# A change to a kernel

A Trainium2 kernel in raw Bass. Each change is traced through the code before it is run; then its result is given, and at the end why.

## The inputs

From the reference program:

~~~python
kernel_name = 'mk_adj_ffn_d1_adj_r2_843f15'
~~~

The reference program's inputs, by name, type and shape:

~~~text
x: float32 [128, 128, 384]
adj: float32 [128, 128, 128]
L0_gnn_Wq: float32 [384, 384]
L0_gnn_Wk: float32 [384, 384]
L0_gnn_Wv: float32 [384, 384]
L0_gnn_bv: float32 [384]
L0_gnn_Wo: float32 [384, 384]
L0_gnn_bo: float32 [384]
L0_ffn_Wqk: float32 [384, 768]
L0_ffn_bqk: float32 [768]
L0_ffn_Wv: float32 [3, 384, 128]
L0_ffn_bv: float32 [3, 128]
L0_ffn_conv_w: float32 [128, 1, 3]
L0_ffn_conv_b: float32 [128]
L0_ffn_glob: float32 [4, 128]
L0_ffn_pos_bias: float32 [64, 64]
L0_ffn_Wg1: float32 [384, 32]
L0_ffn_bg1: float32 [32]
L0_ffn_Wg2: float32 [32, 3]
L0_ffn_bg2: float32 [3]
L0_ffn_Wp: float32 [384, 384]
L0_ffn_bp: float32 [384]
~~~

## The kernel

This version passes the check below. Parts that the changes do not touch are left out, as marked.

~~~python
from contextlib import ExitStack
import concourse.bass as bass
from concourse import mybir
P = 128
ALU = mybir.AluOpType
ACT = mybir.ActivationFunctionType
AXX = mybir.AxisListType.X
F32 = mybir.dt.float32
F32R = mybir.dt.float32r
F16 = mybir.dt.float16
I32 = mybir.dt.int32
NB, T, C = 128, 128, 384
GB = 4
NG = NB // GB
KC = C // P
NH, HD = 12, 32
HPC = P // HD
# ... lines 18 to 24 stand in the diff
QK_SHIFT = 2.0 ** -13
EXP_BITS = 0x7F800000
EXP_ONE = 1 << 23
# ... lines 28 to 30 left out
A_SCALE = float(C) ** -0.5
B_SCALE = float(P) ** -0.5
MASKED = 1.0e30
A_RING, B_RING = 5, 3
EVAC = {"hT": "dve", "qk": "act", "v": "dve", "score": "dve", "turn": "act", "mix": "dve", "proj": "dve"}
# ... lines 36 to 74 stand in the diff
    "pe": """
        A.v.0 A.v.1 A.score.0.0 B.hT.0 B.hT.1 A.score.0.1 B.hT.2 A.score.0.2 A.score.1.0 A.v.2 A.v.3 A.score.1.1
        B.qk.0 B.qk.1 B.v.0 A.score.1.2 B.v.1 A.turn.0.0 B.qk.2 A.turn.0.1 A.turn.0.2 B.v.2 A.score.2.0
        A.score.2.1 A.score.2.2 B.qk.3 A.mix.0 A.turn.1.0 A.turn.1.1 B.qk.4 B.qk.5 A.score.3.0 B.v.3 A.score.3.1
        A.turn.1.2 A.proj.0 A.qk.0 A.mix.1 B.score.0 A.turn.2.0 A.qk.1 A.turn.2.1 A.turn.2.2 B.score.1
        A.score.3.2 A.qk.2 A.qk.3 A.proj.1 A.qk.4 A.qk.5 A.mix.2 B.turn.0 B.turn.1 B.score.2 B.mix.0 B.score.3
        B.mix.1 A.turn.3.0 B.proj.0 A.turn.3.1 B.turn.2 B.proj.1 B.mix.2 A.turn.3.2 A.proj.2 B.turn.3 A.mix.3
        B.proj.2 B.mix.3 A.proj.3 B.proj.3
    """,
# ... lines 84 to 109 stand in the diff
    "pe": """
        A.score.0.0@0 A.score.0.1@0 A.score.0.2@0 B.hT.0@1 B.hT.1@1 B.hT.2@1 A.v.0@0 A.v.1@0 A.score.1.0@0
        A.score.1.1@0 B.qk.0@1 B.v.0@1 B.v.1@1 A.turn.0.0@0 B.qk.1@1 A.score.1.2@0 A.v.2@0 A.turn.0.1@0
        A.score.2.0@0 A.turn.0.2@0 A.mix.0@0 B.v.2@1 A.score.2.1@0 B.v.3@1 A.score.2.2@0 B.qk.2@1 B.qk.3@1
        A.turn.1.0@0 B.qk.4@1 A.score.3.0@0 A.turn.1.1@0 A.turn.1.2@0 A.proj.0@0 B.qk.5@1 A.mix.1@0
# ... lines 115 to 145 left out
    "pool": """
        A.norm.0@0 B.res.0@1 B.res.1@1 B.res.2@1 A.res.0@0 A.norm.1@0 A.res.1@0 A.ln1@0 A.res.2@0 A.res.3@0
        A.norm.2@0 B.res.3@1 B.norm.0@1 A.norm.3@0 A.ln2.0@0 A.ln2.1@0 B.norm.1@1 A.ln2.2@0 A.ln2.3@0 B.norm.2@1
        B.norm.3@1 B.norm.0@0 B.norm.1@0 B.res.0@0 B.norm.2@0 B.norm.3@0 B.res.1@0 B.res.2@0 A.adj@0 B.res.3@0
    """,
    "sp": """
# ... lines 152 to 166 stand in the diff
    program = list(first)
    last = [parse(word) for word in LAST_STEPS.get(engine, "").split()]
    for turn in range(2 if first else 0, NG if last else NG + 2):
        for step in order:
            group = turn - (0 if ahead(step) else 1 if step[0] == "A" else 2)
            if 0 <= group < NG:
                program.append((step, group))
    return program + [(step, NG - 1 - back) for step, back in last]
# ... lines 175 to 186 stand in the diff
            return ctx.enter_context(nc.sbuf_tensor(name, shape, dt))
        def sem(name):
            return ctx.enter_context(nc.semaphore(name))
        bank = {s: [ctx.enter_context(nc.psum_tensor(f"{s}_bank{k}", [P, 512], F32)) for k in range(RING[s])]
                for s in "AB"}
# ... lines 192 to 206 left out
        ident = sb("ident", [P, P])
# ... lines 208 to 218 left out
        conv_in = sb("conv_in", [P, 4])
        conv_neg = sb("conv_neg", [P, 4])
# ... lines 221 to 232 stand in the diff
        V = sb("V", [P, GB, C])
        S = [sb(f"S{k}", [P, NH, T]) for k in range(2)]
        raw_score = sb("raw_score", [P, NH, T])
        PT = [sb(f"PT{k}", [P, HPC * T]) for k in range(KC)]
# ... lines 237 to 240 left out
        mv1 = sb("mv1", [P, GB, 2])
        ve1 = sb("ve1", [P, GB])
        smin = [sb(f"smin{k}", [P, NH]) for k in range(2)]
        smax = [sb(f"smax{k}", [P, NH]) for k in range(2)]
# ... lines 245 to 251 left out
        h2 = sb("h2", [P, GB, C])
# ... lines 253 to 274 left out
        products = {s: sem(f"{s.lower()}_products") for s in ("A", "ahead", "B")}
        evacuated = {(s, e): sem(f"{s.lower()}_{e}_evacuated") for s in ("A", "ahead", "B") for e in ("act", "dve")
                     if (s, e) != ("ahead", "act")}
        hi_ready = {s: sem(f"{s.lower()}_hi_ready") for s in ("A", "ahead", "B")}
        consts_loaded = sem("consts_loaded")
        raw_loaded = [sem(f"raw_loaded{n}") for n in range(8)]
        consts_built, consts_zeroed = sem("consts_built"), sem("consts_zeroed")
        maxima, sums, maxima_turned, tops, tops_spread = (sem(n) for n in (
            "maxima", "sums", "maxima_turned", "tops", "tops_spread"))
        bo_loaded = sem("bo_loaded")
        scale_step, wscale_ready, scales_ready = (sem(n) for n in ("scale_step", "wscale_ready", "scales_ready"))
        qs_stacked, ks_stacked = sem("qs_stacked"), sem("ks_stacked")
        w_hi, w_lo, bias_scaled = sem("w_hi"), sem("w_lo"), sem("bias_scaled")
        w_scaled, w_lo_late = sem("w_scaled"), sem("w_lo_late")
        adj_loaded, adj_scaled, stored = sem("adj_loaded"), sem("adj_scaled"), sem("stored")
        x_loaded = [sem(f"x_loaded{k}") for k in range(2)]
        stats1, moments1, vareps1, rstd1_done, h1_ready = (sem(n) for n in (
# ... lines 292 to 300 stand in the diff
        conv_step, exped2, sums_inverted2, row_factor2, normed2 = (sem(n) for n in (
            "conv_step", "exped2", "sums_inverted2", "row_factor2", "normed2"))
        gate_step, gate_exp = sem("gate_step"), sem("gate_exp")
        program = {e: whole_program(e) for e in ORDER_OF_STEPS}
        def counted(step):
            return "ahead" if ahead(step) else step[0]
# ... lines 307 to 318 left out
        def bank_of(step, g):
            return bank[step[0]][ring_place[step, g] % RING[step[0]]]
        def wait_products(eng, step, g):
            eng.wait_ge(products[counted(step)], product_place[step, g])
        def wait_hi(eng, step, g):
            eng.wait_ge(hi_ready[counted(step)], hi_place[step, g])
        def wait_evacuated(eng, step, g):
            e = evac_engine(step)
            eng.wait_ge(evacuated[counted(step), e], evac_place[e][step, g])
# ... lines 328 to 331 left out
        def following(g):
            return g + 1
        def before(g):
            return g - 1
# ... lines 336 to 347 left out
        rows = [(a_bv, bv_row[:]), (a_bo, bo_row[:]), (b_bv, bvg_row[:, 0:C]), (bg1, bvg_row[:, C:VG]),
# ... lines 349 to 351 left out
        def _(sp):
            sp.dma_start(xin[0][:], dram_group(x, 0)).then_inc(x_loaded[0], 16)
            def load_raw(n):
                src, _, stage, width, _ = raw[n]
                sp.dma_start(staged(stage, width), src).then_inc(raw_loaded[n], 16)
            for n in range(2):
                load_raw(n)
            sp.dma_start(rows[1][1], rows[1][0].unsqueeze(0).broadcast_to([P, C])).then_inc(bo_loaded, 16)
            sp.dma_start(xin[1][:], dram_group(x, 1)).then_inc(x_loaded[1], 16)
            load_raw(2)
            sp.dma_start(adj2[:], dram_group(adj, 0)).then_inc(adj_loaded, 16)
            for n in (3, 4, 5, 6):
                load_raw(n)
            for src, dst in rows[:1] + rows[2:5]:
                sp.dma_start(dst, src.unsqueeze(0).broadcast_to([P, dst.shape[1]])).then_inc(consts_loaded, 16)
            def do(step, g, last):
# ... lines 368 to 392 stand in the diff
                        wait_products(sp, ("A", "score", GB - 1, KC - 1), before(g))
                    src, dst, done = ((q_parts, Qs, qs_stacked), (k_parts, Ks, ks_stacked))[b]
                    heads = dst[:].rearrange("p (c j) t -> p c j t", c=KC)
# ... lines 396 to 400 left out
                if (stage, kind) == ("A", "adj") and not last:
                    wait_evacuated(sp, ("A", "score", GB - 1, KC - 1), g)
                    sp.dma_start(adj2[:], dram_group(adj, following(g))).then_inc(adj_loaded, 16)
                if (stage, kind) == ("B", "proj"):
                    wait_evacuated(sp, step, g)
                    sp.dma_start(out[g * GB + b], x1res[:, b, :]).then_inc(stored, 16)
            groups(sp, "sp", do)
            sp.wait_ge(stored, 16 * NB)
        @block.tensor
        def _(pe):
            pe.wait_ge(consts_built, 1)
            def three_pass(dst, left, right, wait_chunk=None):
                pairs = [(0, 0), (0, 1), (1, 0)]
                for c in range(KC):
                    if wait_chunk:
                        wait_chunk(c)
                    for n, (a, b) in enumerate(pairs):
                        mm = nc.tensor.matmul(dst, left(c)[a], right(c)[b], start=(c == 0 and n == 0),
                                              stop=(c == KC - 1 and n == 2))
                return mm
            def tok(b):
                return slice(b * T, (b + 1) * T)
            def do(step, g, last):
                stage, kind, b, c = step
                if stage == "W":
                    if kind == "warm":
                        for _ in range(WARM[b]):
                            nc.tensor.transpose(bank["B"][2][:, 0:P], ident[:], ident[:])
                        return
                    n = scale_part[b].stop - scale_part[b].start
                    if kind == "turn":
# ... lines 432 to 434 left out
                        nc.tensor.transpose(bank["B"][0][0:n, 0:P], wmax[:, scale_part[b]],
                                            ident[:]).then_inc(maxima_turned, 1)
                    else:
                        pe.wait_ge(tops, b + 1)
                        nc.tensor.matmul(bank["B"][1][:, 0:n], top_col[0:n, b:b + 1].broadcast_to([n, P]),
                                         ident[0:n, 0:n], start=True, stop=True).then_inc(tops_spread, 1)
                    return
                if kind not in EVAC:
                    return
# ... lines 444 to 468 stand in the diff
                            pe.wait_ge(w_lo, 3)
# ... lines 470 to 477 stand in the diff
                            pe.wait_ge(stacked, count(g, 16 * STACK * HPC, 16 * STACK * HPC))
                    for j in range(HPC):
                        mm = nc.tensor.matmul(dst[:, tok(j)], Qs[:, c * HPC + j, tok(b)], Ks[:, c * HPC + j, tok(b)],
                                              start=True, stop=True)
                elif kind == "score":
# ... lines 483 to 485 left out
                    for e in range(NE):
                        mm = nc.tensor.matmul(dst[:, tok(e)], q2[:, e, tok(b)], k2[:, e, tok(b)],
                                              start=True, stop=True)
                elif kind == "turn" and A:
                    pe.wait_ge(normed, count(g, GB * KC, b * KC + c + 1))
                    for j in range(HPC):
                        mm = nc.tensor.transpose(dst[:, tok(j)], S[b % 2][:, c * HPC + j, :], ident[:])
                elif kind == "turn":
                    pe.wait_ge(normed2, count(g, GB, b + 1))
                    for e in range(NE):
                        mm = nc.tensor.transpose(dst[:, tok(e)], S2[b % 2][:, e, :], ident[:])
# ... lines 497 to 511 left out
                elif kind == "proj":
# ... lines 513 to 518 left out
                    L = (oT_hi[b % 2], oT_lo[b % 2]) if A else (yT_hi[b % 2], yT_lo[b % 2])
                    W = WO if A else WP
                    mm = three_pass(dst[:, 0:C], lambda c: [t[:, c, :] for t in L], lambda c: [w[:, c, :] for w in W])
# ... lines 522 to 524 left out
        def _(act):
            def split_hi(n):
# ... lines 527 to 529 left out
                nc.scalar.activation(hi[:], staged(stage, width), ACT.Copy,
                                     scale=wscale[:, col:col + 1]).then_inc(w_hi, 1)
# ... lines 532 to 536 left out
            act.dma_start(bqk_col[:], bqk).then_inc(consts_loaded, 16)
            act.dma_start(conv_in[:, 0:3], conv_w).then_inc(consts_loaded, 16)
            act.dma_start(conv_in[:, 3:4], conv_b).then_inc(consts_loaded, 16)
            act.dma_start(wg2_row[:], wg2.unsqueeze(0).broadcast_to([P, NE, GH])).then_inc(consts_loaded, 16)
            act.dma_start(rows[5][1], rows[5][0].unsqueeze(0).broadcast_to([P, NE])).then_inc(consts_loaded, 16)
            act.wait_ge(consts_built, 1)
            nc.scalar.activation(act_warm[:], ident[:, 0:1], ACT.Exp)
            act.dma_start(staged(V2, VG)[:, :, 0:C], wv2).then_inc(raw_loaded[7], 16)
            act.dma_start(staged(V2, VG)[:, :, C:VG], wg1).then_inc(raw_loaded[7], 16)
# ... lines 546 to 552 stand in the diff
                    weight_sum(b)
                elif stage == "W":
                    wait_evacuated(act, ("A", "qk", 2 * KC - 1, 0), g)
                    heads = Ks[:].rearrange("p (c j) t -> p c j t", c=KC)
                    for n in range(STACK):
# ... lines 558 to 574 stand in the diff
                        act.wait_ge((qs_stacked, ks_stacked)[b // KC], count(g, 16 * STACK * HPC, 0))
                    dst = (q_parts, k_parts)[b // KC][0][:, b % KC, :]
                    nc.scalar.activation(dst, src[:, :], ACT.Copy,
                                         scale=-QK_SHIFT if b < KC else QK_SHIFT).then_inc(hi_ready["ahead"], 1)
                elif kind == "qk":
# ... lines 580 to 584 left out
                    if b == 0:
                        nc.scalar.activation(q2raw[:], src[:, :], ACT.Identity, bias=bqk_col[:, 0:1],
                                             scale=hinv[:, 3:4])
                        ins = nc.scalar.activation(q2[:, 0, :], src[:, :], ACT.Identity, bias=conv_b0[:, 0:1],
                                                   scale=conv_mid[:])
                    elif b < KC:
                        ins = nc.scalar.activation(q2[:, b, :], src[:, :], ACT.Identity, bias=bq_neg[:, b:b + 1],
                                                   scale=q2_unit[:])
                    else:
                        ins = nc.scalar.activation(k2[:, b - KC, :], src[:, :], ACT.Identity, bias=bqk_col[:, b:b + 1],
                                                   scale=hinv[:, 4:5])
# ... lines 596 to 611 left out
                elif kind == "turn":
                    wait_products(act, step, g)
                    dst = PT[c][:, :] if A else PT2[b % 2][:, :]
                    nc.scalar.activation(dst, src[:, 0:dst.shape[1]], ACT.Copy).then_inc(evacuated[stage, "act"], 1)
                elif kind == "mix":
                    wait_products(act, step, g)
                    hi = oT_hi[b % 2] if A else yT_hi[b % 2]
# ... lines 619 to 625 left out
        def _(dve):
            def split_lo(n):
                _, (hi, lo), stage, width, col = raw[n]
                dve.wait_ge(w_hi, n + 1)
                nc.vector.scalar_tensor_tensor(out=lo[:], in0=staged(stage, width), scalar=wscale[:, col:col + 1],
                                               in1=hi[:], op0=ALU.mult, op1=ALU.subtract).then_inc(w_lo, 1)
            k_scale = [0]
            def link_scale(ins):
                ins.then_inc(scale_step, 1)
                k_scale[0] += 1
                dve.wait_ge(scale_step, k_scale[0])
            def weight_max(n):
                _, _, stage, width, col = raw[n]
# ... lines 639 to 650 stand in the diff
                nc.vector.tensor_reduce(top_col[0:n, part:part + 1], bank["B"][0][0:n, 0:P], AXX,
                                        ALU.max).then_inc(tops, 1)
            def weight_scales(part):
# ... lines 654 to 656 left out
                link_scale(nc.vector.tensor_scalar(wtop[:, cols], bank["B"][1][:, 0:n], TINY, None, ALU.max))
                link_scale(nc.vector.tensor_scalar(wexp[:, cols], wtop[:, cols].bitcast(I32), EXP_BITS, None,
                                                   ALU.bitwise_and))
                nc.vector.tensor_scalar(wscale[:, cols].bitcast(I32), wexp[:, cols], -1.0,
                                        float((254 + W_TOP) * EXP_ONE), ALU.mult, ALU.add).then_inc(wscale_ready, 1)
                dve.wait_ge(wscale_ready, part + 1)
            def weight_units(part):
# ... lines 664 to 667 left out
                if part == 0:
# ... lines 669 to 671 left out
                    ins = nc.vector.tensor_scalar(adj_unit[:], s_kk[:], -2.0, None, ALU.mult)
                elif part == 1:
                    ins = nc.vector.tensor_scalar(q2_unit[:], hinv[:, 3:4], -B_SCALE, None, ALU.mult)
                else:
                    ins = nc.vector.tensor_tensor(p_unit[:], winv[:, 6:8], v_inv[:], ALU.mult)
                ins.then_inc(scales_ready, 1)
            def layernorm1(g):
# ... lines 679 to 686 stand in the diff
                dve.wait_ge(stats1, count(g, 1, 1))
                for b in range(GB):
                    ins = nc.vector.bn_aggr(mv1[:, b, :], bn1[:, b, :])
                ins.then_inc(moments1, 1)
            layernorm1(0)
            def scaled_biases():
                dve.wait_ge(scales_ready, 2)
                dve.wait_ge(consts_loaded, 16 * (len(rows) + 3))
# ... lines 695 to 697 left out
                nc.vector.scalar_tensor_tensor(out=conv_b0[:], in0=bqk_col[:, 0:1], scalar=conv_neg[:, 1:2],
                                               in1=conv_neg[:, 3:4], op0=ALU.mult, op1=ALU.add).then_inc(bias_scaled, 1)
                nc.vector.tensor_tensor(conv_mid[:], conv_neg[:, 1:2], hinv[:, 3:4], ALU.mult).then_inc(bias_scaled, 1)
            def value_scales():
                dve.wait_ge(consts_loaded, 16 * (len(rows) + 3))
                for layer, row in enumerate((bv_row, bvg_row)):
                    ins = nc.vector.tensor_reduce(bias_top[:, layer:layer + 1], row[:], AXX, ALU.max,
# ... lines 705 to 721 left out
            def gate(part, g):
# ... lines 723 to 734 left out
                if part == 0:
                    wait_evacuated(dve, ("B", "v", GB - 1, 0), g)
                    link(v.tensor_scalar(g_hid[:], V2[:, :, C:VG], 0.0, None, ALU.max))
                    for e in range(NE):
                        ins = v.tensor_tensor(g_prod[:, e], g_hid[:],
# ... lines 740 to 743 left out
                    ins = v.tensor_reduce(lmax[:], over_e(logit), AXX, ALU.max)
# ... lines 745 to 754 left out
                else:
# ... lines 756 to 760 left out
                    link(v.tensor_reduce(wsum[:], over_e(gates), AXX, ALU.add))
                    link(v.reciprocal(winv[:], wsum[:]))
                    link(v.tensor_tensor(g_w[:], gates[:], each_e(winv), ALU.mult))
# ... lines 764 to 778 stand in the diff
                        weight_scales(b)
                    elif kind == "unit":
                        weight_units(b)
                    elif kind == "values":
                        value_scales()
# ... lines 784 to 797 stand in the diff
                    hi, lo = ((q_parts, k_parts)[b // KC][n][:, b % KC, :] for n in range(2))
                    nc.vector.scalar_tensor_tensor(out=lo, in0=src[:, :], scalar=-QK_SHIFT if b < KC else QK_SHIFT,
                                                   in1=hi, op0=ALU.mult, op1=ALU.subtract).then_inc(freed, 1)
                elif kind == "mix":
                    wait_hi(dve, step, g)
                    hi, lo = (oT_hi[b % 2], oT_lo[b % 2]) if A else (yT_hi[b % 2], yT_lo[b % 2])
                    nc.vector.tensor_tensor(lo[:].rearrange("p c t -> p (c t)"), src[:, 0:C],
                                            hi[:].rearrange("p c t -> p (c t)"),
                                            ALU.subtract).then_inc(freed, 1)
# ... lines 807 to 889 left out
        def _(pool):
# ... lines 891 to 899 left out
            def scale_adj(g):
                pool.wait_ge(adj_loaded, count(g, 16, 16))
# ... lines 902 to 920 stand in the diff
                nc.gpsimd.tensor_scalar(staged(stage, width), staged(stage, width), wscale[:, col:col + 1], 1.0,
                                        ALU.mult, ALU.mult).then_inc(w_scaled, 1)
# ... lines 923 to 929 stand in the diff
                A = stage == "A"
                if kind == "lo":
                    split_lo(b)
                elif stage == "W":
                    pool.wait_ge(scales_ready, 1)
                    scale_adj(0)
                elif kind == "res" and A:
                    if not g == 0:
                        wait_evacuated(pool, ("A", "proj", b, 0), before(g))
                    nc.gpsimd.tensor_tensor(xres[:, b, :], xin[g % 2][:, b, :], bo_row[:], ALU.add).then_inc(xres_ready, 1)
                elif kind == "res":
                    wait_evacuated(pool, ("A", "proj", b, 0), g)
# ... lines 942 to 959 left out
                elif kind == "ln2":
# ... lines 961 to 964 left out
                    nc.gpsimd.tensor_scalar(ve2[:, b:b + 1], mv2[:, b, 1:2], EPS, None, ALU.add).then_inc(vareps2, 1)
# ... lines 966 to 969 left out
                    nc.gpsimd.tensor_scalar(h2[:, b, :], x1[:, b, :], nmean2[:, b:b + 1], rstd2[:, b:b + 1],
                                            ALU.add, ALU.mult).then_inc(h2_ready, 1)
# ... lines 972 to 984 stand in the diff
def kernel(**inputs):
    import numpy as np
    import concourse.bacc as bacc
    from concourse.bass_utils import run_bass_kernel_spmd
    def rows(w):
        w = np.asarray(w)
        return np.ascontiguousarray(w.reshape(w.shape[0] // P, P, w.shape[1]).transpose(1, 0, 2))
    def flat(name):
        return np.ascontiguousarray(np.asarray(inputs[name]).reshape(-1))
    a, f = "L0_gnn_", "L0_ffn_"
# ... lines 995 to 1002 stand in the diff
        "wv": rows(np.asarray(inputs[a + "Wv"]).T),
        "wo": rows(np.asarray(inputs[a + "Wo"]).T),
        "a_bv": flat(a + "bv"),
        "a_bo": flat(a + "bo"),
# ... lines 1007 to 1015 left out
        "b_bp": flat(f + "bp"),
        "conv_w": np.ascontiguousarray(np.asarray(inputs[f + "conv_w"]).reshape(P, 3)),
        "conv_b": np.ascontiguousarray(np.asarray(inputs[f + "conv_b"]).reshape(P, 1)),
    }
# ... lines 1020 to 1026 stand in the diff
~~~

## The check

Each version is built for the chip and then run in the instruction-level simulator with its race detector on. The run must end, and the outputs must be finite and agree with the reference within bounds. A version can fail by a data race, a semaphore race, a deadlock, NaN or inf, wrong values, a read of memory that it has not written, or a refusal by the build. The simulator fills memory that was never written with NaN and refuses most reads of bytes that still belong to an earlier tile.

## Change 1, to the kernel above

~~~diff
--- before.py
+++ after.py
@@ -18,7 +18,6 @@
 STACK = 3
 NE = 3
 GH = 32
-H1_POOL = 2
 VG = C + GH
 EPS = 1e-5
 H_SCALE = 2.0 ** 6
@@ -36,39 +35,42 @@
 RING = {"A": A_RING, "B": B_RING}
 FIRST_STEPS = {
     "pe": """
-        A.hT.0@0 W.turn.0@0 W.spread.0@0 A.hT.1@0 A.hT.2@0 W.warm.1@0 A.qk.0@0 A.qk.1@0 W.turn.1@0 A.qk.2@0
-        A.qk.3@0 W.spread.1@0 A.qk.4@0 A.qk.5@0 W.turn.2@0 A.v.0@0 W.spread.2@0 W.warm.0@0 A.score.0.0@0
-        A.score.0.1@0 A.score.0.2@0 A.v.1@0 A.v.2@0 A.score.1.0@0 A.score.1.1@0 A.v.3@0 A.hT.0@1 A.score.1.2@0
-        A.turn.0.0@0 A.turn.0.1@0 A.score.2.0@0 A.hT.1@1 A.hT.2@1 A.turn.0.2@0 A.score.2.1@0 A.score.2.2@0
-        A.qk.0@1 A.mix.0@0 A.turn.1.0@0 A.qk.1@1 A.turn.1.1@0 A.score.3.0@0 A.score.3.1@0 A.turn.1.2@0 A.qk.2@1
-        A.score.3.2@0 A.qk.3@1 A.mix.1@0 A.turn.2.0@0 A.qk.4@1 A.turn.2.1@0 A.qk.5@1 A.turn.2.2@0 A.proj.0@0
-        A.proj.1@0 A.mix.2@0 A.turn.3.0@0 A.turn.3.1@0 A.turn.3.2@0 A.proj.2@0 A.mix.3@0 A.proj.3@0
+        W.turn.0@0 W.spread.0@0 W.warm.1@0 A.qk.0@0 A.qk.1@0 W.turn.1@0 A.qk.2@0 A.qk.3@0 W.spread.1@0 A.qk.4@0
+        A.qk.5@0 W.turn.2@0 A.v.0@0 W.spread.2@0 W.warm.0@0 A.score.0.0@0 A.score.0.1@0 A.score.0.2@0 A.v.1@0
+        A.v.2@0 A.score.1.0@0 A.score.1.1@0 A.v.3@0 A.score.1.2@0 A.turn.0.0@0 A.turn.0.1@0 A.score.2.0@0
+        A.turn.0.2@0 A.score.2.1@0 A.score.2.2@0 A.qk.0@1 A.mix.0@0 A.turn.1.0@0 A.qk.1@1 A.turn.1.1@0
+        A.score.3.0@0 A.score.3.1@0 A.turn.1.2@0 A.qk.2@1 A.score.3.2@0 A.qk.3@1 A.mix.1@0 A.turn.2.0@0 A.qk.4@1
+        A.turn.2.1@0 A.qk.5@1 A.turn.2.2@0 A.proj.0@0 A.proj.1@0 A.mix.2@0 A.turn.3.0@0 A.turn.3.1@0
+        A.turn.3.2@0 A.proj.2@0 A.mix.3@0 A.proj.3@0
     """,
     "act": """
-        A.hT.0@0 W.hi.0@0 A.hT.1@0 W.hi.1@0 A.hT.2@0 W.sum.5@0 W.sum.4@0 A.qk.0@0 A.qk.1@0 W.sum.3@0 A.qk.2@0
-        A.qk.3@0 W.sum.6@0 A.qk.4@0 A.qk.5@0 W.hi.2@0 W.stack.1@0 A.score.0.0@0 A.score.0.1@0 A.score.0.2@0
-        W.hi.3@0 A.hT.0@1 A.score.1.0@0 W.hi.4@0 A.score.1.1@0 A.score.1.2@0 A.hT.1@1 A.turn.0.0@0 W.hi.5@0
-        A.turn.0.1@0 A.hT.2@1 A.score.2.0@0 A.turn.0.2@0 W.hi.6@0 A.score.2.1@0 A.mix.0@0 A.qk.0@1 A.turn.1.0@0
-        A.qk.1@1 A.turn.1.1@0 W.hi.7@0 A.turn.1.2@0 A.score.2.2@0 A.qk.2@1 A.score.3.0@0 A.score.3.1@0 A.mix.1@0
-        A.qk.3@1 A.turn.2.0@0 A.qk.4@1 A.score.3.2@0 A.turn.2.1@0 A.turn.2.2@0 A.qk.5@1 A.mix.2@0 A.turn.3.0@0
-        A.turn.3.1@0 A.turn.3.2@0 A.mix.3@0
+        A.hT.0@0 W.hi.0@0 A.hT.1@0 W.hi.1@0 A.hT.2@0 A.hT.3@0 W.sum.5@0 W.sum.4@0 A.qk.0@0 A.qk.1@0 W.sum.3@0
+        A.qk.2@0 A.qk.3@0 W.sum.6@0 A.qk.4@0 A.qk.5@0 W.hi.2@0 W.stack.1@0 A.score.0.0@0 A.score.0.1@0
+        A.score.0.2@0 W.hi.3@0 A.hT.0@1 A.score.1.0@0 W.hi.4@0 A.score.1.1@0 A.score.1.2@0 A.hT.1@1 A.turn.0.0@0
+        W.hi.5@0 A.turn.0.1@0 A.hT.2@1 A.hT.3@1 A.score.2.0@0 A.turn.0.2@0 W.hi.6@0 A.score.2.1@0 A.mix.0@0
+        A.qk.0@1 A.turn.1.0@0 A.qk.1@1 A.turn.1.1@0 W.hi.7@0 A.turn.1.2@0 A.score.2.2@0 A.qk.2@1 A.score.3.0@0
+        A.score.3.1@0 A.mix.1@0 A.qk.3@1 A.turn.2.0@0 A.qk.4@1 A.score.3.2@0 A.turn.2.1@0 A.turn.2.2@0 A.qk.5@1
+        A.mix.2@0 A.turn.3.0@0 A.turn.3.1@0 A.turn.3.2@0 A.mix.3@0
     """,
     "dve": """
-        W.max.0@0 W.share.0@0 W.max.1@0 W.top.0@0 W.scale.0@0 W.max.2@0 W.lo.0@0 A.hT.0@0 A.hT.1@0 A.hT.2@0
-        W.max.7@0 W.unit.0@0 A.qk.0@0 W.lo.1@0 A.qk.1@0 A.qk.2@0 W.top.1@0 W.scale.1@0 W.unit.1@0 A.qk.3@0
-        A.qk.4@0 A.qk.5@0 A.ln1@0 W.lo.2@0 W.top.2@0 W.values.0@0 W.scale.2@0 A.score.0.0@0 A.v.0@0
+        W.max.0@0 W.max.1@0 W.top.0@0 W.scale.0@0 W.max.2@0 W.lo.0@0 A.hT.0@0 A.hT.1@0 A.hT.2@0
+        A.hT.3@0 W.max.7@0 W.unit.0@0 A.qk.0@0 W.lo.1@0 A.qk.1@0 A.qk.2@0 W.top.1@0 W.scale.1@0 W.unit.1@0
+        A.qk.3@0 A.qk.4@0 A.qk.5@0 A.ln1@0 W.lo.2@0 W.top.2@0 W.values.0@0 W.scale.2@0 A.score.0.0@0 A.v.0@0
         A.score.0.1@0 A.v.1@0 A.score.0.2@0 A.v.2@0 A.smax.0@0 A.score.1.0@0 A.norm.0@0 A.hT.0@1 A.score.1.1@0
-        A.score.1.2@0 A.v.3@0 W.bias.0@0 A.smax.1@0 A.norm.1@0 A.hT.1@1 A.score.2.0@0 A.hT.2@1 A.score.2.1@0
-        A.score.2.2@0 W.lo.3@0 W.unit.2@0 A.mix.0@0 A.qk.0@1 A.qk.1@1 A.smax.2@0 A.score.3.0@0 A.norm.2@0
-        A.score.3.1@0 A.qk.2@1 A.score.3.2@0 A.qk.3@1 A.mix.1@0 A.qk.4@1 A.smax.3@0 A.norm.3@0 A.proj.0@0
-        A.qk.5@1 A.proj.1@0 A.ln2.0@0 A.mix.2@0 A.ln2.1@0 A.proj.2@0 A.ln2.2@0 A.mix.3@0 A.proj.3@0 A.ln2.3@0
+        A.score.1.2@0 A.v.3@0 W.bias.0@0 A.smax.1@0 A.norm.1@0 A.hT.1@1 A.score.2.0@0 A.hT.2@1 A.hT.3@1
+        A.score.2.1@0 A.score.2.2@0 W.lo.3@0 W.unit.2@0 A.mix.0@0 A.qk.0@1 A.qk.1@1 A.smax.2@0 A.score.3.0@0
+        A.norm.2@0 A.score.3.1@0 A.qk.2@1 A.score.3.2@0 A.qk.3@1 A.mix.1@0 A.qk.4@1 A.smax.3@0 A.norm.3@0
+        A.proj.0@0 A.qk.5@1 A.proj.1@0 A.ln2.0@0 A.mix.2@0 A.ln2.1@0 A.proj.2@0 A.ln2.2@0 A.mix.3@0 A.proj.3@0
+        A.ln2.3@0
     """,
     "pool": """
-        A.res.0@0 A.ln1@0 A.h1@1 W.adj.0@0 A.res.1@0 A.res.2@0 A.norm.0@0 A.res.3@0 W.lo.4@0 A.norm.1@0 W.lo.5@0
-        W.lo.6@0 A.norm.2@0 W.lo.7@0 A.norm.3@0 A.adj@0 A.ln2.0@0 A.ln2.1@0 A.ln2.2@0 A.ln2.3@0
+        A.res.0@0 A.ln1@0 A.h1.0@1 A.h1.1@1 W.adj.0@0 A.res.1@0 A.res.2@0 A.norm.0@0 A.h1.2@1 A.res.3@0 W.lo.4@0
+        A.norm.1@0 A.h1.3@1 W.lo.5@0 W.lo.6@0 A.norm.2@0 W.lo.7@0 A.norm.3@0 A.adj@0 A.ln2.0@0 A.ln2.1@0
+        A.ln2.2@0 A.ln2.3@0
     """,
     "sp": """
-        A.stack.0@0 A.stack.1@0 A.adj@0 A.res@0 A.stack.0@1 A.stack.1@1 A.xT@1
+        A.hT.0@0 A.hT.1@0 A.hT.2@0 A.hT.3@0 A.stack.0@0 A.stack.1@0 A.res@0 A.hT.0@1 A.hT.1@1 A.hT.2@1 A.hT.3@1
+        A.adj@0 A.stack.0@1 A.stack.1@1
     """,
 }
 ORDER_OF_STEPS = {
@@ -84,26 +86,27 @@
     "act": """
         B.hT.0 B.hT.1 A.score.0.0 B.hT.2 A.score.0.1 A.score.0.2 B.qk.0 B.qk.1 A.score.1.0 A.score.1.1
         A.score.1.2 A.turn.0.0 A.turn.0.1 A.turn.0.2 B.qk.2 A.score.2.0 B.qk.3 A.turn.1.0 A.hT.0 A.mix.0 A.hT.1
-        A.turn.1.1 A.hT.2 B.qk.4 A.score.2.1 B.qk.5 A.score.2.2 A.turn.1.2 A.qk.0 A.mix.1 A.score.3.0 A.qk.1
-        A.turn.2.0 A.turn.2.1 A.turn.2.2 A.score.3.1 B.gate.0 A.score.3.2 B.score.0 A.qk.2 B.gate.1 B.score.1
-        B.turn.0 A.mix.2 B.turn.1 A.qk.3 B.mix.0 B.score.2 A.qk.4 B.mix.1 A.qk.5 B.turn.2 B.score.3 A.turn.3.0
-        A.turn.3.1 B.mix.2 A.turn.3.2 A.mix.3 B.turn.3 B.mix.3
+        A.turn.1.1 A.hT.2 A.hT.3 B.qk.4 A.score.2.1 B.qk.5 A.score.2.2 A.turn.1.2 A.qk.0 A.mix.1 A.score.3.0
+        A.qk.1 A.turn.2.0 A.turn.2.1 A.turn.2.2 A.score.3.1 B.gate.0 A.score.3.2 B.score.0 A.qk.2 B.gate.1
+        B.score.1 B.turn.0 A.mix.2 B.turn.1 A.qk.3 B.mix.0 B.score.2 A.qk.4 B.mix.1 A.qk.5 B.turn.2 B.score.3
+        A.turn.3.0 A.turn.3.1 B.mix.2 A.turn.3.2 A.mix.3 B.turn.3 B.mix.3
     """,
     "dve": """
         A.ln1 A.v.0 A.v.1 A.score.0.0 A.score.0.1 B.hT.0 B.hT.1 A.score.0.2 B.hT.2 A.smax.0 A.norm.0 A.v.2 A.v.3
         A.score.1.0 A.score.1.1 A.score.1.2 B.v.0 A.smax.1 B.v.1 A.norm.1 B.conv A.score.2.0 A.score.2.1
-        A.score.2.2 A.hm.0 B.v.2 A.hm.1 A.hm.2 A.hT.0 A.mix.0 A.smax.2 A.hT.1 A.hT.2 B.v.3 A.score.3.0 A.proj.0
-        A.norm.2 A.score.3.1 A.qk.0 A.mix.1 B.gate.0 B.score.0 A.qk.1 A.score.3.2 B.gate.1 B.score.1 B.gate.2
-        B.norm.0 A.qk.2 B.norm.1 A.smax.3 A.norm.3 B.score.2 A.qk.3 B.mix.0 A.proj.1 B.norm.2 B.score.3 B.mix.1
-        B.proj.0 A.qk.4 A.mix.2 A.qk.5 B.norm.3 B.proj.1 A.ln2.0 B.mix.2 A.ln2.1 A.proj.2 A.mix.3 A.ln2.2
-        B.mix.3 B.proj.2 A.proj.3 A.ln2.3 B.proj.3
+        A.score.2.2 B.v.2 A.hT.0 A.mix.0 A.smax.2 A.hT.1 A.hT.2 A.hT.3 B.v.3 A.score.3.0 A.proj.0 A.norm.2
+        A.score.3.1 A.qk.0 A.mix.1 B.gate.0 B.score.0 A.qk.1 A.score.3.2 B.gate.1 B.score.1 B.gate.2 B.norm.0
+        A.qk.2 B.norm.1 A.smax.3 A.norm.3 B.score.2 A.qk.3 B.mix.0 A.proj.1 B.norm.2 B.score.3 B.mix.1 B.proj.0
+        A.qk.4 A.mix.2 A.qk.5 B.norm.3 B.proj.1 A.ln2.0 B.mix.2 A.ln2.1 A.proj.2 A.mix.3 A.ln2.2 B.mix.3
+        B.proj.2 A.proj.3 A.ln2.3 B.proj.3
     """,
     "pool": """
-        A.res.0 A.ln1 A.res.1 B.res.0 B.res.1 A.norm.0 A.res.2 A.res.3 A.norm.1 A.hx.0 A.hx.1 A.hx.2 A.norm.2
-        B.norm.0 B.norm.1 B.res.2 A.norm.3 B.norm.2 B.norm.3 A.ln2.0 B.res.3 A.ln2.1 A.ln2.2 A.ln2.3 A.adj
+        A.res.0 A.ln1 A.res.1 B.res.0 B.res.1 A.norm.0 A.res.2 A.res.3 A.norm.1 A.h1.0 A.h1.1 A.h1.2 A.h1.3
+        A.norm.2 B.norm.0 B.norm.1 B.res.2 A.norm.3 B.norm.2 B.norm.3 A.ln2.0 B.res.3 A.ln2.1 A.ln2.2 A.ln2.3
+        A.adj
     """,
     "sp": """
-        A.stat A.rows A.xT A.stack.0 A.res A.adj A.stack.1 B.proj.0 B.proj.1 B.proj.2 B.proj.3
+        A.hT.0 A.hT.1 A.hT.2 A.hT.3 A.stack.0 A.res A.adj A.stack.1 B.proj.0 B.proj.1 B.proj.2 B.proj.3
     """,
 }
 LAST_STEPS = {
@@ -152,15 +155,15 @@
         B.proj.0@1 B.proj.1@1 A.res@0 B.proj.2@1 B.proj.3@1 B.proj.0@0 A.adj@0 B.proj.1@0 B.proj.2@0 B.proj.3@0
     """,
 }
-def turned(step, g):
-    return step[:2] == ("A", "hT") and g >= TURNED
+def crossed(step):
+    return step[:2] == ("A", "hT")
 def parse(word):
     word, _, group = word.partition("@")
     stage, kind, *at = word.split(".")
     step = (stage, kind, *([int(n) for n in at] + [0, 0])[:2])
     return (step, int(group)) if group else step
 def ahead(step):
-    return step[0] == "A" and step[1] in ("hT", "qk", "stack", "xT", "stat", "rows", "hx", "hm")
+    return step[0] == "A" and step[1] in ("hT", "qk", "stack", "h1")
 def whole_program(engine):
     first = [parse(word) for word in FIRST_STEPS.get(engine, "").split()]
     order = [parse(word) for word in ORDER_OF_STEPS[engine].split()]
@@ -175,12 +178,11 @@
 GATE_LINKS = 17
 WARM = (24, 12)
 LATE = 4
-TURNED = 2
 def evac_engine(step):
     return "dve" if step[:2] == ("A", "qk") else EVAC.get(step[1])
 def count(group, per_group, k):
     return group * per_group + k
-def build(nc, x, xT, stat_rows, adj, wq, wk, wv, wo, a_bv, a_bo, wqk, bqk, wv2, wg1, wp, b_bv, bg1, wg2, bg2, b_bp,
+def build(nc, x, adj, wq, wk, wv, wo, a_bv, a_bo, wqk, bqk, wv2, wg1, wp, b_bv, bg1, wg2, bg2, b_bp,
           conv_w, conv_b, out):
     with ExitStack() as ctx:
         def sb(name, shape, dt=F32):
@@ -221,12 +223,11 @@
         conv_b0 = sb("conv_b0", [P, 1])
         xin = [sb(f"xin{k}", [P, GB, C]) for k in range(2)]
         xres = sb("xres", [P, GB, C])
-        xt = sb("xt", [P, KC, GB * T])
-        h1 = xt[:].rearrange("p c n -> p (c n)").rearrange("p (b n) -> p b n", b=GB)
+        h1 = sb("h1", [P, 2, C])
+        h1_parts = sb("h1_parts", [P, GB, 2, C], F16)
+        h1T = sb("h1T", [P, GB, 2 * KC, T], F16)
         stat = [sb(f"stat{k}", [P, 2, GB]) for k in range(2)]
-        stat_wide = sb("stat_wide", [P, 2, GB * T])
-        hT_hi = {s: sb(f"{s.lower()}_hT_hi", [P, KC, GB * T], F16) for s in "AB"}
-        hT_lo = {s: sb(f"{s.lower()}_hT_lo", [P, KC, GB * T], F16) for s in "AB"}
+        hT_hi, hT_lo = (sb(f"b_hT_{p}", [P, KC, GB * T], F16) for p in ("hi", "lo"))
         q_parts, k_parts = ([sb(f"{n}_{p}", [P, KC, GB * T], F16) for p in ("hi", "lo")] for n in "qk")
         Qs = sb("Qs", [STACK * HD, NH, GB * T], F16)
         Ks = sb("Ks", [STACK * HD, NH, GB * T], F16)
@@ -292,9 +293,7 @@
             "stats1", "moments1", "vareps1", "rstd1_done", "h1_ready"))
         stats2, moments2, vareps2, rstd2_done, h2_ready = (sem(n) for n in (
             "stats2", "moments2", "vareps2", "rstd2_done", "h2_ready"))
-        h1_share_ready = sem("h1_share_ready")
-        xT_loaded, stat_stored, stat_spread = sem("xT_loaded"), sem("stat_stored"), sem("stat_spread")
-        centred, hx_ready = sem("centred"), sem("hx_ready")
+        h1_turned = sem("h1_turned")
         xres_ready, x1res_ready = sem("xres_ready"), sem("x1res_ready")
         maxed, exped, guard, row_factor, normed = (sem(n) for n in (
             "maxed", "exped", "guard", "row_factor", "normed"))
@@ -368,25 +367,15 @@
                 stage, kind, b, _ = step
                 if (stage, kind) == ("A", "res") and g + 2 < NG:
                     sp.wait_ge(xres_ready, count(g, GB, GB))
-                    if g == 0:
-                        sp.wait_ge(h1_share_ready, 1)
+                    sp.wait_ge(h1_ready, count(g, GB, GB))
                     sp.dma_start(xin[g % 2][:], dram_group(x, g + 2)).then_inc(x_loaded[g % 2], 16)
-                if (stage, kind) == ("A", "xT") and not last:
-                    if following(g) == TURNED:
-                        wait_products(sp, ("A", "hT", KC - 1, 0), g)
-                    else:
-                        wait_evacuated(sp, ("A", "hT", KC - 1, 0), g)
-                    sp.dma_start(xt[:], xT[following(g)]).then_inc(xT_loaded, 16)
-                if (stage, kind) == ("A", "stat"):
-                    sp.wait_ge(rstd1_done, count(g, 1, 1))
-                    sp.dma_start(stat_rows[g].rearrange("q b t -> t q b"), stat[g % 2][:],
-                                 allow_slow_non_contiguous=True).then_inc(stat_stored, 16)
-                if (stage, kind) == ("A", "rows"):
-                    sp.wait_ge(stat_stored, count(g - TURNED, 16, 16))
-                    if g > TURNED:
-                        sp.wait_ge(hx_ready, count(g - TURNED, KC, 0))
-                    sp.dma_start(stat_wide[:], stat_rows[g].rearrange("q b t -> q (b t)").unsqueeze(0)
-                                 .broadcast_to([P, 2, GB * T])).then_inc(stat_spread, 16)
+                if (stage, kind) == ("A", "hT"):
+                    wait_evacuated(sp, step, g)
+                    if b == 0 and not g == 0:
+                        wait_products(sp, ("A", "v", GB - 1, 0), before(g))
+                        wait_products(sp, ("A", "qk", 2 * KC - 1, 0), before(g))
+                    sp.dma_start_transpose(h1T[:, b, :, :],
+                                           h1_parts[:, b, :, :].rearrange("p n c -> p (n c)")).then_inc(h1_turned, 16)
                 if (stage, kind) == ("A", "stack"):
                     wait_evacuated(sp, ("A", "qk", (b + 1) * KC - 1, 0), g)
                     if not g == 0:
@@ -444,25 +433,25 @@
                 A = stage == "A"
                 wait_bank(pe, step, g)
                 dst = bank_of(step, g)
-                wait_hT = (lambda c: wait_evacuated(pe, (stage, "hT", c, 0), g)) if b == 0 else None
+                wait_hT = (lambda c: wait_evacuated(pe, ("B", "hT", c, 0), g)) if b == 0 and not A else None
+                if A and kind == "qk" and b == 0:
+                    pe.wait_ge(h1_turned, count(g, 16 * GB, 16 * GB))
+                def columns(c):
+                    return [h1T[:, :, n + c, :] for n in (0, KC)] if A else [h[:, c, :] for h in (hT_hi, hT_lo)]
+                def tokens(c):
+                    return [h1T[:, b, n + c, :] for n in (0, KC)] if A else [h[:, c, tok(b)] for h in (hT_hi, hT_lo)]
                 if kind == "hT":
                     if b == 0:
-                        if A:
-                            pe.wait_ge(h1_ready, count(g, 1, 1))
-                            if g == 0:
-                                pe.wait_ge(h1_share_ready, 1)
-                        else:
-                            pe.wait_ge(h2_ready, count(g, GB, GB))
-                    h = h1 if A else h2
+                        pe.wait_ge(h2_ready, count(g, GB, GB))
                     for n in range(GB):
-                        mm = nc.tensor.transpose(dst[:, tok(n)], h[:, n, b * P:(b + 1) * P], ident[:])
+                        mm = nc.tensor.transpose(dst[:, tok(n)], h2[:, n, b * P:(b + 1) * P], ident[:])
                 elif kind == "qk":
                     if g == 0 and b % KC == 0:
                         pe.wait_ge(w_lo if A else w_lo_late, 1 + b // KC)
                     W = ((WQ, WK) if A else (WQ2, WK2))[b // KC]
                     m = b % KC
                     mm = three_pass(dst[:, :], lambda c: [w[:, c, m * P:(m + 1) * P] for w in W],
-                                    lambda c: [h[stage][:, c, :] for h in (hT_hi, hT_lo)], wait_hT)
+                                    columns, wait_hT)
                 elif kind == "v":
                     if g == 0 and b == 0:
                         if A:
@@ -470,8 +459,7 @@
                         else:
                             pe.wait_ge(w_lo_late, 4)
                     W, n = (WV, C) if A else (WV2, VG)
-                    mm = three_pass(dst[:, 0:n], lambda c: [h[stage][:, c, tok(b)] for h in (hT_hi, hT_lo)],
-                                    lambda c: [w[:, c, :] for w in W], wait_hT)
+                    mm = three_pass(dst[:, 0:n], tokens, lambda c: [w[:, c, :] for w in W], wait_hT)
                 elif kind == "score" and A:
                     if b == 0 and c == 0:
                         for stacked in (qs_stacked, ks_stacked):
@@ -546,7 +534,7 @@
             def do(step, g, last):
                 stage, kind, b, c = step
                 A = stage == "A"
-                src = bank_of(step, g) if kind in EVAC and not turned(step, g) else None
+                src = bank_of(step, g) if kind in EVAC and not crossed(step) else None
                 if kind == "hi":
                     split_hi(b)
                 elif kind == "sum":
@@ -558,17 +546,16 @@
                         for j in range(HPC // 2, HPC):
                             act.dma_start(heads[n * HD:(n + 1) * HD, :, j, :],
                                           k_parts[n % 2][j * HD:(j + 1) * HD, :, :]).then_inc(ks_stacked, 16)
-                elif kind == "hT" and A and g >= TURNED:
-                    act.wait_ge(hx_ready, count(g - TURNED, KC, b + 1))
-                    if b == 0:
-                        wait_products(act, ("A", "v", GB - 1, 0), before(g))
-                        wait_products(act, ("A", "qk", 2 * KC - 1, 0), before(g))
-                    nc.scalar.activation(hT_hi["A"][:, b, :], xt[:, b, :], ACT.Copy, scale=H_SCALE)\
+                elif kind == "hT" and A:
+                    act.wait_ge(h1_ready, count(g, GB, b + 1))
+                    if b == 0 and not g == 0:
+                        act.wait_ge(h1_turned, count(g, 16 * GB, 0))
+                    nc.scalar.activation(h1_parts[:, b, 0, :], h1[:, b % 2, :], ACT.Copy, scale=H_SCALE)\
                         .then_inc(hi_ready["ahead"], 1)
                 elif kind == "hT":
                     wait_products(act, step, g)
-                    nc.scalar.activation(hT_hi[stage][:, b, :], src[:, :], ACT.Copy, scale=H_SCALE)\
-                        .then_inc(hi_ready[counted(step)], 1)
+                    nc.scalar.activation(hT_hi[:, b, :], src[:, :], ACT.Copy, scale=H_SCALE)\
+                        .then_inc(hi_ready["B"], 1)
                 elif kind == "qk" and A:
                     wait_products(act, step, g)
                     if not g == 0:
@@ -639,12 +626,6 @@
                 dve.wait_ge(raw_loaded[n], 32 if n == 7 else 16)
                 nc.vector.tensor_reduce(wmax[:, col:col + 1], staged(stage, width), mybir.AxisListType.XY,
                                         ALU.max, apply_absolute_value=True).then_inc(maxima, 1)
-            def h_share():
-                dve.wait_ge(rstd1_done, 1)
-                for b in range(H1_POOL, GB):
-                    ins = nc.vector.tensor_scalar(h1[:, b, :], xin[0][:, b, :], mv1[:, b, 0:1], stat[0][:, 1, b:b + 1],
-                                                  ALU.subtract, ALU.mult)
-                ins.then_inc(h1_share_ready, 1)
             def weight_tops(part):
                 n = scale_part[part].stop - scale_part[part].start
                 dve.wait_ge(maxima_turned, part + 1)
@@ -679,8 +660,6 @@
                 dve.wait_ge(x_loaded[g % 2], count(g // 2, 16, 16))
                 if g > 0:
                     dve.wait_ge(vareps1, count(g, 1, 0))
-                if g == 1:
-                    dve.wait_ge(h1_share_ready, 1)
                 for b in range(GB):
                     ins = nc.vector.bn_stats(bn1[:, b, :], xin[g % 2][:, b, :])
                 ins.then_inc(stats1, 1)
@@ -764,15 +743,13 @@
             def do(step, g, last):
                 stage, kind, b, c = step
                 A = stage == "A"
-                src = bank_of(step, g) if kind in EVAC and not turned(step, g) else None
+                src = bank_of(step, g) if kind in EVAC and not crossed(step) else None
                 freed = evacuated[counted(step), "dve"] if stage != "W" else None
                 if kind == "lo":
                     split_lo(b)
                 elif stage == "W":
                     if kind == "max":
                         weight_max(b)
-                    elif kind == "share":
-                        h_share()
                     elif kind == "top":
                         weight_tops(b)
                     elif kind == "scale":
@@ -784,14 +761,12 @@
                     else:
                         scaled_biases()
                         consts_done()
-                elif kind == "hm":
-                    dve.wait_ge(centred, count(g - TURNED, KC, b + 1))
-                    nc.vector.tensor_tensor(xt[:, b, :], xt[:, b, :], stat_wide[:, 1, :], ALU.mult).then_inc(hx_ready, 1)
                 elif kind == "hT":
                     wait_hi(dve, step, g)
-                    rows_T = xt[:, b, :] if turned(step, g) else src[:, :]
-                    nc.vector.scalar_tensor_tensor(out=hT_lo[stage][:, b, :], in0=rows_T, scalar=H_SCALE,
-                                                   in1=hT_hi[stage][:, b, :], op0=ALU.mult, op1=ALU.subtract)\
+                    rows_in, hi, lo = ((h1[:, b % 2, :], h1_parts[:, b, 0, :], h1_parts[:, b, 1, :]) if A else
+                                       (src[:, :], hT_hi[:, b, :], hT_lo[:, b, :]))
+                    nc.vector.scalar_tensor_tensor(out=lo, in0=rows_in, scalar=H_SCALE, in1=hi,
+                                                   op0=ALU.mult, op1=ALU.subtract)\
                         .then_inc(freed, 1)
                 elif kind == "qk":
                     wait_hi(dve, step, g)
@@ -902,19 +877,19 @@
                 nc.gpsimd.tensor_scalar(adj2[:], adj2[:], adj_unit[:], 1.0, ALU.mult, ALU.mult).then_inc(adj_scaled, 1)
             def statistics1(g):
                 pool.wait_ge(moments1, count(g, 1, 1))
-                if g >= TURNED + 2:
-                    pool.wait_ge(stat_stored, count(g - TURNED, 16, -16))
                 nmean1, rstd1 = stat[g % 2][:, 0, :], stat[g % 2][:, 1, :]
                 nc.gpsimd.tensor_scalar(nmean1, mv1[:, :, 0], -1.0, None, ALU.mult)
                 nc.gpsimd.tensor_scalar(ve1[:], mv1[:, :, 1], EPS, None, ALU.add).then_inc(vareps1, 1)
                 pool.wait_ge(vareps1, count(g, 1, 1))
                 nc.gpsimd.tensor_tensor(rstd1, ve1[:], half[:], ALU.pow).then_inc(rstd1_done, 1)
-            def normed_rows1(g):
+            def normed_rows1(g, b):
                 pool.wait_ge(rstd1_done, count(g, 1, 1))
-                for b in range(H1_POOL if g == 0 else GB):
-                    ins = nc.gpsimd.tensor_scalar(h1[:, b, :], xin[g % 2][:, b, :], stat[g % 2][:, 0, b:b + 1],
-                                                  stat[g % 2][:, 1, b:b + 1], ALU.add, ALU.mult)
-                ins.then_inc(h1_ready, 1)
+                if b >= 2:
+                    wait_evacuated(pool, ("A", "hT", b - 2, 0), g)
+                elif not g == 0:
+                    wait_evacuated(pool, ("A", "hT", b + 2, 0), before(g))
+                nc.gpsimd.tensor_scalar(h1[:, b % 2, :], xin[g % 2][:, b, :], stat[g % 2][:, 0, b:b + 1],
+                                        stat[g % 2][:, 1, b:b + 1], ALU.add, ALU.mult).then_inc(h1_ready, 1)
             def split_lo(n):
                 _, (hi, lo), stage, width, col = raw[n]
                 pool.wait_ge(w_hi, n + 1)
@@ -923,7 +898,8 @@
                 pool.wait_ge(w_scaled, n + 1 - LATE)
                 nc.gpsimd.tensor_tensor(lo[:], staged(stage, width), hi[:], ALU.subtract).then_inc(w_lo_late, 1)
             statistics1(0)
-            normed_rows1(0)
+            for b in range(GB):
+                normed_rows1(0, b)
             pool.wait_ge(bo_loaded, 16)
             def do(step, g, last):
                 stage, kind, b, c = step
@@ -972,13 +948,7 @@
                 elif kind == "ln1" and not last:
                     statistics1(following(g))
                 elif kind == "h1":
-                    wait_products(pool, ("A", "hT", KC - 1, 0), before(g))
-                    normed_rows1(g)
-                elif kind == "hx":
-                    if b == 0:
-                        pool.wait_ge(xT_loaded, count(g - TURNED, 16, 16))
-                        pool.wait_ge(stat_spread, count(g - TURNED, 16, 16))
-                    nc.gpsimd.tensor_tensor(xt[:, b, :], xt[:, b, :], stat_wide[:, 0, :], ALU.add).then_inc(centred, 1)
+                    normed_rows1(g, b)
                 elif kind == "adj" and not last:
                     scale_adj(following(g))
             groups(pool, "pool", do)
@@ -995,8 +965,6 @@
     wv2 = np.asarray(inputs[f + "Wv"]).transpose(1, 0, 2).reshape(C, C)
     arrays = {
         "x": np.ascontiguousarray(inputs["x"]),
-        "xT": np.ascontiguousarray(np.asarray(inputs["x"]).reshape(NG, GB, T, KC, P).transpose(0, 4, 3, 1, 2)
-                                   .reshape(NG, P, KC, GB * T)),
         "adj": np.ascontiguousarray(inputs["adj"]),
         "wq": rows(np.asarray(inputs[a + "Wq"]).T),
         "wk": rows(np.asarray(inputs[a + "Wk"]).T),
@@ -1020,7 +988,6 @@
     nc = bacc.Bacc("TRN2", target_bir_lowering=False, num_devices=1)
     aps = {n: nc.dram_tensor(f"in_{n}", v.shape, F32, kind="ExternalInput").ap() for n, v in arrays.items()}
     out = nc.dram_tensor("out", (NB, T, C), F32, kind="ExternalOutput").ap()
-    stat_rows = nc.dram_tensor("stat_rows", (NG, 2, GB, T), F32, kind="Internal").ap()
-    build(nc, out=out, stat_rows=stat_rows, **aps)
+    build(nc, out=out, **aps)
     r = run_bass_kernel_spmd(nc, [{f"in_{n}": v for n, v in arrays.items()}], core_ids=[0])
     return r.results[0]["out"]
~~~

### Trace

1. Hunks in order.
- `H1_POOL` goes. PE's first list loses `A.hT`; act and dve gain `A.hT.3` and sp gains four `A.hT` steps per group; pool gains `A.h1.0` to `A.h1.3`.
- Steady lists: dve loses `A.hm`, pool swaps `A.hx` for `A.h1`, sp swaps `stat`, `rows`, `xT` for `A.hT`.
- `turned` becomes `crossed`; `ahead` now holds `h1`. `TURNED`, `xT`, `stat_rows` go.
- `xt`, `stat_wide` and A's `hT_hi/lo` go; `h1` (two slots), `h1_parts`, `h1T` come. Five semaphores give way to `h1_turned`, and `h1_share_ready` goes.
- SP issues DMA transposes. PE reads `h1T` for A's qk and v. Act writes hi and DVE writes lo into `h1_parts`.
- Pool's `normed_rows1` runs one row block at a time. The host drops `xT`.

2. Space per partition. Removed: 6144 (`xt`) + 4096 (`stat_wide`) + 6144 (A hi and lo) = 16384 bytes. Added: 3072 + 6144 + 6144 = 15360. The total falls by 1024 bytes.

3. Is the two-slot `h1` overwritten too early? Pool at g=0: b=0 and b=1 write slots 0 and 1 with no earlier reader. b=2 waits `("A", "hT", b - 2, 0)`, DVE's lo of b=0. That lo came after `wait_hi`, so act's read is finished as well. At g=1, b=0 waits for lo of b=2 at g=0. In a middle group such as 16, b=3 waits for lo of b=1 in group 16. Both readers are covered.

4. Is `h1_parts` overwritten while a transpose reads it? Act at g=1, b=0 runs `act.wait_ge(h1_turned, count(g, 16 * GB, 0))`, which is 64, all four transposes of group 0. At g=31 it is 1984. DVE's lo follows act's hi through `hi_ready`, so it inherits the order. SP reads after `wait_evacuated(sp, step, g)`, which implies both halves.

5. `h1_turned` is shared by four DMAs in flight, which can finish out of order. Every wait is at a full multiple of 64: PE at 64(g+1), act at 64g. Could group g+1 fill a gap in group g? Its first transpose waits on `A.v.3` and `A.qk.5` products of group g, and PE reached those after its own wait at `A.qk.0`. No foreign increment can meet the wait.

6. `h1T` WAR: the same two product waits cover all reads of group g-1, and steps b=1 to 3 follow on SP's stream. PE waits once at `A.qk.0`; `A.v.0@0` stands after it in PE's first list, and matmuls run in program order by the Trainium skill's TensorE page.

7. Legality and layout of the transpose. Source `[128, 768]` fp16, destination `[128, 6, 128]` in SBUF, issued by SP. The Trainium skill's DMA page asks for a hardware queue, 2-byte data, SBUF destination, a multiple of 16 partitions and 32-byte alignment. Steps of 1536 bytes within the tiles keep relative alignment. The flat order is hi channels 0..383, then lo, giving blocks 0..2 and 3..5; `h1T[:, b, n + c, :]` with n in (0, KC) matches that. Only SP transposes, so the page's two-stream corruption does not arise. The builder's treatment of the 3-D destination is not printed.

8. The moving operand `h1T[:, :, n + c, :]` is 4 runs of 128, 512 columns, against `dst[:, :]` of 512. Partition dim is dim 0. Token order b·128+t agrees with `tok(b)`. Stationary `[128,128]` and moving `[128,384]` for v agree too.

9. `xin` reuse: SP's `A.res` at g waits `xres_ready` 4(g+1) and `h1_ready` 4(g+1). At g=0 that is 4 and 4. DVE's `bn_stats` is older through `moments1` and `rstd1_done`. `stat` is now read by pool alone, so the dropped `stat_stored` wait has no reader left to protect. `h_share`'s removed waits guarded `h1`, `mv1` and `xin[0]` reads that no longer exist.

10. Start-up cycle? Pool's prelude stops at b=2 for DVE `A.hT.0@0`, which follows `W.lo.0`. That needs act `W.hi.0`, behind act `A.hT.0@0`, which needs only `h1_ready` 1. The W chain uses PE and DVE. Act `A.hT.2` then gets `h1_ready` 3. It moves.

11. First list, group 1: pool `A.h1.2@1` waits for DVE `A.hT.0@1`, which follows DVE `A.norm.0@0`; pool's `A.norm.0@0` stands before `A.h1.2@1`. Pool `A.h1.3@1` comes after `A.norm.1@0`, as DVE's `A.hT.1@1` comes after its own `A.norm.1@0`. Pool `W.lo.4` needs act `W.hi.4`, issued before act `A.hT.2@1`. SP `A.res@0` needs pool `A.res.3@0`, behind `A.h1.2@1`, which needs nothing later from SP. It closes.

12. Steady turn, say t=10. Pool runs `A.norm.1 A.h1.0 A.h1.1 A.h1.2 A.h1.3 A.norm.2`. `ahead` gives h1 group 10, and `A.ln1` at group 9 prepares `following(9)` = 10, matching. `A.h1.2` needs DVE `A.hT.0`, which needs act `A.hT.0`, behind act `A.turn.1.0`, which needs pool `A.norm.1`, already past.

13. `A.h1.3` needs DVE `A.hT.1`, behind DVE `A.mix.0` and `A.smax.2`. Act has `A.hT.3` before `A.score.2.1` and `A.score.2.2`. Question: does `A.smax.2` wait for those act steps? That would be a new cycle, since the old `hx` chain depended only on DVE steps before `A.smax.2`. The body of smax is left out. The lists place each smax directly before the next score evacuation into the single `raw_score` (`A.smax.2 ... A.score.3.0`), which suits a reduction over raw scores needing only DVE's own work. This stays an open risk and not a shown fault.

14. Last groups: `range(2, NG)` covers ahead steps up to group 31; the printed `LAST_STEPS` of pool have no h1. SP's `A.res` is guarded by `g + 2 < NG`. Counts at g=31 end at 2048 for `h1_turned`, with PE as the waiter.

15. PSUM: A's hT takes no bank on PE now, and `src` is None for `crossed` steps, so `bank_of` is not asked for an absent key. The ring table's construction is left out; the printed lines are consistent with it.

16. Weighing: every new buffer has a writer and a full-count wait on each side. The riskiest access is the SP transpose from `h1_parts` into `h1T`, closed by `pe.wait_ge(h1_turned, count(g, 16 * GB, 16 * GB))`. The remaining doubt is step 13's possible cycle, then the builder's shape checks. The forecast is a pass.

Verdict before the run: it passes the check (chance of passing: 73 in 100).

### Result

The version passed the check. It also gave the right result on a Trainium2 chip.

## Why change 1 passed

A near version deadlocked:

~~~text
DeadlockException: Deadlock detected!
simulate(): machine quiescent with 37 timeline(s) still parked — deadlock:
  core 0 I-1901: parked on SemWait { wait: SyncWait { sync_type: semaphore, id: 153, ant_name: Some("h1_turned"), wait_mode: sem_ge_imm, wait_value: Some(128), wait_reg: None }, receive_overhead_ns: 29 }
  core 0 I-20258: parked on SemWait { wait: SyncWait { sync_type: semaphore, id: 100, ant_name: Some("a_products"), wait_mode: sem_ge_imm, wait_value: Some(17), wait_reg: None }, receive_overhead_ns: 8 }
[cut]
~~~

From that version to this one:

~~~diff
--- before.py
+++ after.py
@@ -70,6 +70,6 @@
     """,
     "sp": """
-        A.hT.0@0 A.hT.1@0 A.hT.2@0 A.hT.3@0 A.stack.0@0 A.stack.1@0 A.adj@0 A.res@0 A.hT.0@1 A.hT.1@1 A.hT.2@1
-        A.hT.3@1 A.stack.0@1 A.stack.1@1
+        A.hT.0@0 A.hT.1@0 A.hT.2@0 A.hT.3@0 A.stack.0@0 A.stack.1@0 A.res@0 A.hT.0@1 A.hT.1@1 A.hT.2@1 A.hT.3@1
+        A.adj@0 A.stack.0@1 A.stack.1@1
     """,
 }
~~~

The place most open to breakage was SP's first list, where one in-order stream now carries both a wait on old scores and the transposes of the next group.

The rule, from the code: SP's stream meets its waits in list order, so nothing that a wait needs may depend on a later SP step.

SP's `A.adj@0` waits for `A.score.3.2@0` to be evacuated. On PE that score stands behind `A.qk.0@1`, which runs `pe.wait_ge(h1_turned, count(g, 16 * GB, 16 * GB))`: 64 + 64 = 128 at g = 1. Only SP's `A.hT.0@1` to `A.hT.3@1` bring the count from 64 to 128. The printed list puts them before `A.adj@0`, which keeps it right.

The near version had `A.adj@0` first, closing the loop. Its message shows `h1_turned` parked at 128. The other wait, `a_products` at 17, is likely for `A.mix.0@0`: sixteen non-ahead A products stand before PE's `A.qk.0@1`, and that mix is next.

The earlier kernel could keep `A.adj@0` early because PE's `A.hT` steps transposed group 1 without SP. In steady turns, `A.hT.0` to `A.hT.3` precede `A.adj`.

The trace in hindsight. The forecast was right. Steps 3 to 6 decided the buffer reuse and counts, and their numbers recount. Step 11 followed `A.res@0` but ended "It closes" without tracing `A.adj@0` against `A.hT.0@1` and PE's `A.qk.0@1`, the loop that parked the near version.

Step 13 is false in "directly before the next score evacuation": `A.norm.0 A.v.2 A.v.3` stand between `A.smax.0` and `A.score.1.0`. Its "only on DVE steps before" leaves out that the old chain also ran through SP's `xT`, `stat` and `rows` steps; the previous turn's `A.hT.2`, for which the `xT` load waited past the switch, does come before this turn's `A.smax.2` on DVE's stream.

Steps 13 and 15 rested on left-out lines, step 7 partly on builder behaviour. The pass settles those doubts for the simulator, the chip result for one run.

To carry over. When work moves onto a queue that already holds waits, trace each wait ahead of the new step through the other engines' lists, and check that it does not need the new step's own increment, above all in hand-written first lists.
